# A change to a kernel

A Trainium2 kernel in Tile for eight cores. Each change is traced through the code before it is run; then its result is given, and at the end why.

## The inputs

From the reference program:

~~~python
kernel_name = 'mk_seq_preln_d1_jaxref_r8_d156d5'
~~~

The reference program's inputs, by name, type and shape, before any split over the cores:

~~~text
L0_attn_x: bfloat16 [8, 256, 128]
L0_attn_WQ: bfloat16 [1024, 128]
L0_attn_bQ: bfloat16 [1024]
L0_attn_WK: bfloat16 [1024, 128]
L0_attn_bK: bfloat16 [1024]
L0_attn_WV: bfloat16 [1024, 128]
L0_attn_bV: bfloat16 [1024]
L0_attn_WO: bfloat16 [128, 1024]
L0_attn_bO: bfloat16 [128]
L0_attn_Wg: bfloat16 [1024, 128]
L0_attn_bg: bfloat16 [1024]
L0_attn_alpha_logit: bfloat16 [16, 64]
L0_attn_ln_gamma: bfloat16 [128]
L0_attn_ln_beta: bfloat16 [128]
L0_ffn_W1: bfloat16 [8, 512, 128]
L0_ffn_W2: bfloat16 [8, 128, 512]
L0_ffn_Wr: bfloat16 [8, 128]
~~~

## The kernel

This version passes the check below.

~~~python
import concourse.bass as bass
from concourse import mybir
from concourse.masks import make_identity
BF = mybir.dt.bfloat16
F32 = mybir.dt.float32
I32 = mybir.dt.int32
AF = mybir.ActivationFunctionType
OP = mybir.AluOpType
CORES = ("core_a", "core_b", "hbm")
EPS = 1e-5
NT = 8
NG = 4
E, F = 8, 512
def input_shard_spec():
    return {"L0_attn_x": (CORES, None, None)}
def kernel(tc, ins, outs):
    nc = tc.nc
    with tc.sbuf_pool(name="sb", bufs=1) as sb, tc.psum_pool(name="ps", bufs=1) as ps:
        with tc.manual_schedule():
            body(tc, nc, ins, outs, sb, ps)
def body(tc, nc, ins, outs, sb, ps):
    V, S, G, P = nc.vector, nc.scalar, nc.gpsimd, nc.tensor
    out = outs[0]
    def tile(shape, dt, name):
        return sb.tile(shape, dt, name=name)
    def pproj(name, shape=(128, 2, 256), dt=F32):
        return ps.tile(list(shape), dt, name=name, tag="proj", bufs=3)
    x_sb = tile([128, 2, 128], BF, "x_sb")
    pk1 = tile([8, 128], BF, "pk1")
    pk2 = tile([10, 128], BF, "pk2")
    bias = tile([128, 2, 1024], BF, "bias")
    wr = tile([8, 128], BF, "wr")
    bvb = tile([128, 1024], BF, "bvb")
    bob = tile([128, 128], BF, "bob")
    wT = {n: tile([128, 1, 1024], BF, n + "T") for n in ("WQ", "WK", "WV", "Wg")}
    woT = tile([128, 8, 128], BF, "woT")
    w1T = tile([128, 1, E * F], BF, "w1T")
    w2T = tile([128, 4, E * 128], BF, "w2T")
    def row(n):
        return ins[n].rearrange("(o c) -> o c", o=1)
    def rows8(n):
        return ins[n].rearrange("(n p) -> n p", p=128)
    nc.sync.dma_start(out=x_sb[:], in_=ins["L0_attn_x"][0].rearrange("(j p) d -> p j d", p=128))
    nc.scalar.preload_act_table_set("natural_log_exp_and_others")
    nc.scalar.dma_start(out=pk1[:], in_=ins["L0_attn_alpha_logit"].rearrange("h i -> (h i)").rearrange("(n p) -> n p", p=128))
    nc.scalar.dma_start(out=pk2[8:9, :], in_=row("L0_attn_ln_gamma"))
    nc.scalar.dma_start(out=pk2[9:10, :], in_=row("L0_attn_ln_beta"))
    for n in ("WQ", "WK", "WV", "Wg"):
        nc.sync.dma_start_transpose(out=wT[n][:], in_=ins["L0_attn_" + n][:, :])
    nc.sync.dma_start_transpose(out=woT[:], in_=ins["L0_attn_WO"][:, :])
    nc.sync.dma_start_transpose(out=w1T[:], in_=ins["L0_ffn_W1"].rearrange("e f d -> (e f) d"))
    nc.sync.dma_start_transpose(out=w2T[:], in_=ins["L0_ffn_W2"].rearrange("e d f -> (e d) f"))
    KS = [tile([128, 2, 2304], BF, f"KS{i}") for i in range(3)]
    KL = tile([128, NT, 2, 128], BF, "KL")
    def zero(eng, ap):
        eng.memset(ap.bitcast(F32), 0.0)
    warm = tile([128, 512], BF, "warm")
    zero(V, warm[:])
    vb = tile([128, 2], F32, "vb")
    V.memset(vb[:, 0:1], EPS * EPS)
    V.memset(vb[:, 1:2], EPS)
    mhalf = tile([128, 1], F32, "mhalf")
    V.memset(mhalf[:], -0.5)
    ones = tile([128, 256], BF, "ones")
    V.memset(ones[:], 1.0)
    zero(V, bias[:, 0, :])
    zero(V, bias[:, 1, :])
    S.copy(KL[:, :, :, 64:128], warm[:, 0:64].unsqueeze(1).unsqueeze(1).to_broadcast([128, NT, 2, 64]))
    ident = tile([128, 128], BF, "ident")
    make_identity(nc, ident[:])
    G.dma_start(out=pk2[0:8, :], in_=rows8("L0_attn_bK"))
    iot = tile([128, 2, 72], F32, "iot")
    io8 = tile([128, 8], F32, "io8")
    G.iota(iot[:, 0, :], pattern=[[-1, 72]], base=8, channel_multiplier=0, allow_small_or_imprecise_dtypes=True)
    G.iota(iot[:, 1, :], pattern=[[1, 72]], base=-64, channel_multiplier=0, allow_small_or_imprecise_dtypes=True)
    G.dma_start(out=bias[0:1, 0, :], in_=row("L0_attn_bQ"))
    G.dma_start(out=bias[0:1, 1, :], in_=row("L0_attn_bg"))
    zero(G, KS[0][:].rearrange("p a b -> p (a b)"))
    G.dma_start(out=bvb[:], in_=row("L0_attn_bV").to_broadcast([128, 1024]))
    zero(G, KS[1][:].rearrange("p a b -> p (a b)"))
    zero(G, KS[2][:].rearrange("p a b -> p (a b)"))
    wps = ps.tile([128, 512], F32, name="wps", tag="S", bufs=2)
    for _ in range(5):
        P.matmul(wps[:], warm[:, 0:128], warm[:], start=True, stop=True)
    st = tile([128, 2, 6], F32, "st")
    mv = tile([128, 2, 2], F32, "mv")
    lnv = tile([128, 2, 2], F32, "lnv")
    rr = tile([128, 2, 2], F32, "rr")
    xn = tile([128, 2, 128], BF, "xn")
    gbf = tile([128, 2], F32, "gbf")
    lgf = tile([128, 8], F32, "lgf")
    nla = tile([128, 8], F32, "nla")
    xnT = tile([128, 256], BF, "xnT")
    bk = tile([128, 8], F32, "bk")
    wrT = tile([128, 8], BF, "wrT")
    arg = tile([128, 2, NT, 72], F32, "arg")
    EF = tile([128, 2, NT, 72], BF, "EF")
    a64 = tile([128, NT], BF, "a64")
    Et, Ft = EF[:, 0], EF[:, 1]
    def args(lo, hi):
        n = hi - lo
        V.tensor_tensor(out=arg[:, :, lo:hi], in0=nla[:, lo:hi].unsqueeze(1).unsqueeze(3).to_broadcast([128, 2, n, 72]),
                        in1=iot[:].unsqueeze(2).to_broadcast([128, 2, n, 72]), op=OP.mult)
    def exps(lo, hi):
        S.activation(EF[:, :, lo:hi], arg[:, :, lo:hi], AF.Exp)
    pk1T = pproj("pk1T", (128, 8), BF)
    P.transpose(pk1T[:], pk1[:], ident[0:8, 0:8])
    for j in range(2):
        V.bn_stats(out=st[:, j, :], in_=x_sb[:, j, :])
    for j in range(2):
        V.bn_aggr(out=mv[:, j, :], in_=st[:, j, :])
    V.tensor_scalar_max(lgf[:], pk1T[:], -9.7)
    S.activation(lnv[:, 0, :], mv[:, :, 1], AF.Ln, scale=1.0 + EPS, bias=vb[:, 0:1])
    S.activation(rr[:, 0, :], lnv[:, 0, :], AF.Exp, scale=-0.5)
    S.activation(nla[:], lgf[:], AF.Exp, scale=-1.0)
    S.activation(nla[:], nla[:], AF.Ln, bias=1.0)
    for _ in range(2):
        P.matmul(wps[:], warm[:, 0:128], warm[:], start=True, stop=True)
    pT = pproj("pT", (128, 256), BF)
    for j in range(2):
        V.tensor_scalar(out=xn[:, j, :], in0=x_sb[:, j, :], scalar1=mv[:, j, 0:1], scalar2=rr[:, 0, j:j + 1],
                        op0=OP.subtract, op1=OP.mult)
        P.transpose(pT[:, j * 128:(j + 1) * 128], xn[:, j, :], ident[:])
    pk2T = pproj("pk2T", (128, 10), BF)
    P.transpose(pk2T[:], pk2[:], ident[0:10, 0:10])
    args(0, 2)
    exps(0, 2)
    V.tensor_copy(gbf[:], pk2T[:, 8:10])
    V.tensor_scalar(out=xnT[:], in0=pT[:], scalar1=gbf[:, 0:1], scalar2=gbf[:, 1:2], op0=OP.mult, op1=OP.add)
    V.tensor_copy(bk[:], pk2T[:, 0:8])
    args(2, 8)
    S.activation(a64[:], nla[:], AF.Exp, scale=-64.0)
    S.activation(lnv[:, 1, :], mv[:, :, 1], AF.Ln, bias=vb[:, 1:2])
    S.activation(rr[:, 1, :], lnv[:, 1, :], AF.Exp, scale=-0.5)
    base = tile([128, 2, 128], F32, "base")
    xl = tile([128, 2, 128], F32, "xl")
    Qr = tile([128, NT, 256], BF, "Qr")
    Kr = tile([128, NT, 256], BF, "Kr")
    Gt = tile([128, NT, 256], BF, "Gt")
    Vt = tile([128, 2, 1024], BF, "Vt")
    QA = tile([128, NT, 128], BF, "QA")
    KA = tile([128, NT, 128], BF, "KA")
    QD = tile([128, NT, 256], BF, "QD")
    QL = tile([128, NT, 2, 64], BF, "QL")
    OG = tile([128, NT, 256], BF, "OG")
    A0 = tile([128, NT, 2, 128], BF, "A0")
    A1 = tile([128, NT, 2, 2, 128], BF, "A1")
    x1 = tile([128, 2, 128], F32, "x1")
    def residual():
        for j in range(2):
            G.tensor_scalar(out=xl[:, j, :], in0=x_sb[:, j, :], scalar1=mv[:, j, 0:1], scalar2=rr[:, 1, j:j + 1],
                            op0=OP.subtract, op1=OP.mult)
        G.tensor_tensor(out=base[:], in0=xl[:], in1=x_sb[:], op=OP.add)
        G.tensor_tensor(out=base[:], in0=base[:], in1=bob[:].unsqueeze(1).to_broadcast([128, 2, 128]), op=OP.add)
    def proj(n, g, dst, func, i=None):
        pp = pproj("pp")
        for u in range(2):
            k = 2 * g + u
            if i is not None:
                P.matmul(pp[:, u, :], bias[:, i, k * 128:(k + 1) * 128], ones[:], start=True, stop=False)
            P.matmul(pp[:, u, :], wT[n][:, 0, k * 128:(k + 1) * 128], xnT[:], start=i is None, stop=True)
        def evac():
            if i is not None:
                S.activation(dst[:, 2 * g:2 * g + 2, :], pp[:], func)
                return
            for u in range(2):
                k = 2 * g + u
                S.activation(dst[:, k, :], pp[:, u, :], func, bias=bk[:, k:k + 1])
        return evac
    def qk(g):
        e = [proj("WQ", g, Qr, AF.Copy, 0), proj("WK", g, Kr, AF.Identity)]
        return lambda: [f() for f in e]
    def vproj(g):
        pv = pproj("pv")
        c = slice(256 * g, 256 * g + 256)
        for j in range(2):
            P.matmul(pv[:, j, :], xnT[:, j * 128:(j + 1) * 128], wT["WV"][:, 0, c], start=True, stop=True)
        return lambda: V.tensor_tensor(out=Vt[:, :, c], in0=pv[:], in1=bvb[:, c].unsqueeze(1).to_broadcast([128, 2, 256]), op=OP.add)
    def gproj(g):
        return proj("Wg", g, Gt, AF.Silu, 1)
    def off(q, j):
        return 576 * q - 64 * (q % 2) + 128 * j
    def decay(g):
        a = slice(2 * g, 2 * g + 2)
        def bc(tab, lo, n, blocks):
            return tab[:, a, lo:lo + n].unsqueeze(2).to_broadcast([128, 2, blocks, n])
        V.tensor_tensor(out=QD[:, a, :].rearrange("p a (b t) -> p a b t", t=16),
                        in0=Qr[:, a, :].rearrange("p a (b t) -> p a b t", t=16), in1=bc(Et, 0, 16, 16), op=OP.mult)
        q64 = Qr[:, a, :].rearrange("p a (b h t) -> p a b h t", b=2, h=2)
        k64 = Kr[:, a, :].rearrange("p a (b h t) -> p a b h t", b=2, h=2)
        V.tensor_tensor(out=QL[:, a], in0=q64[:, :, :, 1, :], in1=bc(Et, 8, 64, 2), op=OP.mult)
        V.tensor_tensor(out=KL[:, a, :, 0:64], in0=k64[:, :, :, 0, :], in1=bc(Ft, 0, 64, 2), op=OP.mult)
        ks = KS[g % 3][:].rearrange("p a (q c) -> p a q c", q=4)
        kb = Kr[:, a, :].rearrange("p a (q t) -> p a q t", t=64)
        for j in range(4):
            n = 16 * (j + 1)
            V.tensor_tensor(out=ks[:, :, :, 128 * j:128 * j + n], in0=kb[:, :, :, 0:n], in1=bc(Ft, 56 - 16 * j, n, 4), op=OP.mult)
    def decayA(g):
        a = slice(2 * g, 2 * g + 2)
        far = a64[:, a].unsqueeze(2).to_broadcast([128, 2, 64])
        G.tensor_tensor(out=QA[:, a, 0:64], in0=Qr[:, a, 128:192], in1=Et[:, a, 8:72], op=OP.mult)
        G.tensor_tensor(out=KA[:, a, 64:128], in0=Kr[:, a, 64:128], in1=Ft[:, a, 0:64], op=OP.mult)
        G.tensor_tensor(out=QA[:, a, 64:128], in0=QL[:, a, 1, :], in1=far, op=OP.mult)
        G.tensor_tensor(out=KA[:, a, 0:64], in0=KL[:, a, 0, 0:64], in1=far, op=OP.mult)
    def smm(A, b, g, o0, w):
        def mm(u, hh, lhs, rhs, o, n, start):
            r = slice(64 * hh, 64 * hh + 64)
            o += u * w + o0
            P.matmul(A[:, hh, o:o + n], lhs(r), rhs(r), start=start, stop=True, skip_group_check=True)
        for u in range(2):
            p = 2 * g + u
            for half in range(2):
                if half:
                    for hh in range(2):
                        mm(u, hh, lambda r: KL[r, p, b, :], lambda r: QL[r, p, b, :], 64, 64, True)
                for j in range(4):
                    q = 2 * b + half
                    o = off(q, j)
                    t0 = 64 * half + 16 * j
                    for hh in range(2):
                        mm(u, hh, lambda r: KS[g % 3][r, u, o:o + 128], lambda r: QD[r, p, b * 128 + t0:b * 128 + t0 + 16], t0, 16, half == 0)
    def causal(a, pat):
        G.affine_select(out=a, in_=a, pattern=pat, compare_op=OP.is_ge, fill=0.0, base=0, channel_multiplier=-1)
    def s0(g):
        A = ps.tile([128, 2, 512], F32, name="A", tag="S", bufs=2)
        smm(A, 0, g, 0, 128)
        a = slice(2 * g, 2 * g + 2)
        def evac():
            S.copy(A0[:, a].rearrange("p u h t -> p h u t"), A[:, :, 0:256].rearrange("p h (u t) -> p h u t", u=2))
            causal(A0[:, a].rearrange("p u h t -> p (u h) t"), [[0, 4], [1, 128]])
        return evac
    def s1(g):
        A = ps.tile([128, 2, 512], F32, name="A", tag="S", bufs=2)
        a = slice(2 * g, 2 * g + 2)
        smm(A, 1, g, 256, 128)
        for u in range(2):
            p = 2 * g + u
            for hh in range(2):
                r = slice(64 * hh, 64 * hh + 64)
                P.matmul(A[:, hh, u * 128:u * 128 + 128], KA[r, p, :], QA[r, p, :], start=True, stop=True, skip_group_check=True)
        def evac():
            S.copy(A1[:, a, :, 1, :].rearrange("p u h t -> p h u t"), A[:, :, 256:512].rearrange("p h (u t) -> p h u t", u=2))
            causal(A1[:, a, :, 1, :], [[0, 2], [0, 2], [1, 128]])
            S.copy(A1[:, a, :, 0, :].rearrange("p u h t -> p h u t"), A[:, :, 0:256].rearrange("p h (u t) -> p h u t", u=2))
        return evac
    def av(g, halves=(0, 1)):
        O = ps.tile([128, 2, 2, 128], F32, name="O", tag="O", bufs=1)
        for b in halves:
            for u in range(2):
                p = 2 * g + u
                for s in range(b + 1):
                    for hh in range(2):
                        h = 2 * p + hh
                        rhs = A0[:, p, hh, :] if b == 0 else A1[:, p, hh, s, :]
                        P.matmul(O[64 * hh:64 * hh + 64, u, b, :], Vt[:, s, 64 * h:64 * h + 64], rhs, start=s == 0, stop=s == b, skip_group_check=True)
        a = slice(2 * g, 2 * g + 2)
        lo, hi = 128 * halves[0], 128 * halves[-1] + 128
        return lambda: V.tensor_tensor(out=OG[:, a, lo:hi], in0=O[:].rearrange("p u b t -> p u (b t)")[:, :, lo:hi], in1=Gt[:, a, lo:hi], op=OP.mult)
    st2 = tile([128, 2, 6], F32, "st2")
    mv2 = tile([128, 2, 2], F32, "mv2")
    ve = tile([128, 2], F32, "ve")
    r2 = tile([128, 2], F32, "r2")
    xn2 = tile([128, 2, 128], BF, "xn2")
    x2T = tile([128, 256], BF, "x2T")
    lgt = tile([128, 2, 8], F32, "lgt")
    m8 = tile([128, 2, 8], F32, "m8")
    i8 = tile([128, 2, 8], mybir.dt.uint32, "i8")
    i8f = tile([128, 2, 8], F32, "i8f")
    w12 = tile([128, 2, 2], F32, "w12")
    dl = tile([128, 2], F32, "dl")
    gate = tile([128, 2, 8], F32, "gate")
    g2 = tile([128, 2, 8], F32, "g2")
    hT = tile([128, 2, E, 4, 128], BF, "hT")
    mine = tile([128, 2, 128], BF, "mine")
    def wo(j):
        y = pproj("y", (128, 128))
        for p in range(NT):
            P.matmul(y[:], OG[:, p, j * 128:(j + 1) * 128], woT[:, p, :], start=p == 0, stop=p == NT - 1)
        V.tensor_tensor(out=x1[:, j, :], in0=y[:], in1=base[:, j, :], op=OP.add)
        V.bn_stats(out=st2[:, j, :], in_=x1[:, j, :])
        V.bn_aggr(out=mv2[:, j, :], in_=st2[:, j, :])
        V.tensor_scalar(out=ve[:, j:j + 1], in0=mv2[:, j, 1:2], scalar1=EPS, scalar2=None, op0=OP.add)
        G.tensor_tensor(out=r2[:, j:j + 1], in0=ve[:, j:j + 1], in1=mhalf[:], op=OP.pow)
    def ln2(j):
        V.tensor_scalar(out=xn2[:, j, :], in0=x1[:, j, :], scalar1=mv2[:, j, 0:1], scalar2=r2[:, j:j + 1],
                        op0=OP.subtract, op1=OP.mult)
        pT = pproj("pT2", (128, 128), BF)
        P.transpose(pT[:], xn2[:, j, :], ident[:])
        V.tensor_copy(x2T[:, j * 128:(j + 1) * 128], pT[:])
    def router(j):
        pl = pproj("pl", (128, 8))
        P.matmul(pl[:], x2T[:, j * 128:(j + 1) * 128], wrT[:], start=True, stop=True)
        V.tensor_copy(lgt[:, j, :], pl[:])
        V.max(out=m8[:, j, :], in_=lgt[:, j, :])
        V.max_index(out=i8[:, j, :], in_max=m8[:, j, :], in_values=lgt[:, j, :])
        V.tensor_tensor(out=dl[:, j:j + 1], in0=m8[:, j, 0:1], in1=m8[:, j, 1:2], op=OP.subtract)
        V.tensor_copy(i8f[:, j, :], i8[:, j, :])
        S.activation(dl[:, j:j + 1], dl[:, j:j + 1], AF.Tanh, scale=0.5)
        V.tensor_scalar(out=w12[:, j, 0:1], in0=dl[:, j:j + 1], scalar1=0.5, scalar2=0.5, op0=OP.mult, op1=OP.add)
        V.tensor_scalar(out=w12[:, j, 1:2], in0=dl[:, j:j + 1], scalar1=-0.5, scalar2=0.5, op0=OP.mult, op1=OP.add)
        V.tensor_scalar(out=gate[:, j, :], in0=io8[:], scalar1=i8f[:, j, 0:1], scalar2=w12[:, j, 0:1], op0=OP.is_equal, op1=OP.mult)
        V.tensor_scalar(out=g2[:, j, :], in0=io8[:], scalar1=i8f[:, j, 1:2], scalar2=w12[:, j, 1:2], op0=OP.is_equal, op1=OP.mult)
        V.tensor_tensor(out=gate[:, j, :], in0=gate[:, j, :], in1=g2[:, j, :], op=OP.add)
    def ffn1(j, q):
        ph = ps.tile([128, 2, 4, 128], F32, name="ph", tag="S", bufs=2)
        for u in range(2):
            e = 2 * q + u
            for k in range(4):
                P.matmul(ph[:, u, k, :], w1T[:, 0, e * F + k * 128:e * F + (k + 1) * 128], x2T[:, j * 128:(j + 1) * 128], start=True, stop=True)
        S.activation(hT[:, j, 2 * q:2 * q + 2], ph[:], AF.Silu)
    def ffn2(j, q):
        py = pproj("py", (128, 2, 128))
        for u in range(2):
            e = 2 * q + u
            for k in range(4):
                P.matmul(py[:, u, :], hT[:, j, e, k, :], w2T[:, k, e * 128:(e + 1) * 128], start=k == 0, stop=k == 3)
        for u in range(2):
            e = 2 * q + u
            V.scalar_tensor_tensor(out=(mine if e == E - 1 else x1)[:, j, :], in0=py[:, u, :], scalar=gate[:, j, e:e + 1], in1=x1[:, j, :],
                                   op0=OP.mult, op1=OP.add)
    every = tile([64, 2, 8, 2, 128], BF, "every")
    def exchange(j):
        with tc.collective(replica_groups=[list(range(8))], shared_outs=[every[:, j]], sems=1) as cc:
            (recv,) = cc.sems
            inc = cc.remote_dma_broadcast_einops(every[:, j], mine[:, j, :], remote_sem=recv, repeat="R (q s) f -> S q R s f", sizes={"s": 2})
            cc.wait_inc(recv, inc, acquire=[every[:, j]])
        nc.sync.dma_start(out=out[:, j * 128:(j + 1) * 128, :].rearrange("r (q s) d -> q r (s d)", s=2), in_=every[:, j].rearrange("q r s d -> q r (s d)"))
    def routerw():
        G.dma_start(out=wr[:], in_=ins["L0_ffn_Wr"][:, :])
        G.dma_start(out=bob[:], in_=row("L0_attn_bO").to_broadcast([128, 128]))
        G.iota(io8[:], pattern=[[1, 8]], base=0, channel_multiplier=0, allow_small_or_imprecise_dtypes=True)
    def routerw2():
        wrp = pproj("wrp", (128, 8), BF)
        P.transpose(wrp[:], wr[:], ident[0:8, 0:8])
        V.tensor_copy(wrT[:], wrp[:])
    q = [None] * NG
    vv = [None] * NG
    ge = [None] * NG
    q[0] = qk(0)
    q[0]()
    q[1] = qk(1)
    decay(0)
    exps(2, 8)
    q[1]()
    decayA(0)
    vv[0] = vproj(0)
    a0, a1 = s0(0), s1(0)
    vv[0]()
    decay(1)
    q[2] = qk(2)
    a0()
    a1()
    decayA(1)
    vv[1] = vproj(1)
    vv[1]()
    q[2]()
    ge[0] = gproj(0)
    a0, a1 = s0(1), s1(1)
    decay(2)
    ge[0]()
    o = av(0)
    o()
    a0()
    a1()
    decayA(2)
    routerw()
    q[3] = qk(3)
    vv[2] = vproj(2)
    q[3]()
    vv[2]()
    ge[1] = gproj(1)
    ge[1]()
    a0, a1 = s0(2), s1(2)
    decay(3)
    o = av(1)
    o()
    a0()
    a1()
    decayA(3)
    vv[3] = vproj(3)
    vv[3]()
    ge[2] = gproj(2)
    ge[2]()
    ge[3] = gproj(3)
    a0, a1 = s0(3), s1(3)
    ge[3]()
    a0()
    residual()
    a1()
    o = av(2)
    o()
    routerw2()
    o = av(3, (0,))
    o()
    wo(0)
    o = av(3, (1,))
    o()
    ln2(0)
    wo(1)
    ffn1(0, 0)
    router(0)
    ffn1(0, 1)
    ffn2(0, 0)
    ln2(1)
    ffn1(0, 2)
    ffn2(0, 1)
    router(1)
    ffn1(0, 3)
    ffn2(0, 2)
    ffn1(1, 0)
    ffn2(0, 3)
    exchange(0)
    ffn1(1, 1)
    ffn2(1, 0)
    ffn1(1, 2)
    ffn2(1, 1)
    ffn1(1, 3)
    ffn2(1, 2)
    ffn2(1, 3)
    exchange(1)
~~~

## The check

Each version is built for the chip and then run in the instruction-level simulator with its race detector on. The run must end, and the outputs must be finite and agree with the reference within bounds. A version can fail by a data race, a semaphore race, a deadlock, NaN or inf, wrong values, a read of memory that it has not written, or a refusal by the build. The simulator fills memory that was never written with NaN and refuses most reads of bytes that still belong to an earlier tile. Tile gives a tile its slot at its first write; tiles of one tag take their slots in the order in which the code first writes them, while other ready work may be reordered; a deadlock over slots is found when the kernel is built.

## Change 1, to the kernel above

~~~diff
--- before.py
+++ after.py
@@ -50,7 +50,7 @@
     nc.sync.dma_start_transpose(out=woT[:], in_=ins["L0_attn_WO"][:, :])
     nc.sync.dma_start_transpose(out=w1T[:], in_=ins["L0_ffn_W1"].rearrange("e f d -> (e f) d"))
     nc.sync.dma_start_transpose(out=w2T[:], in_=ins["L0_ffn_W2"].rearrange("e d f -> (e d) f"))
-    KS = [tile([128, 2, 2304], BF, f"KS{i}") for i in range(3)]
+    KS = [tile([128, 2, 2304], BF, f"KS{i}") for i in range(2)]
     KL = tile([128, NT, 2, 128], BF, "KL")
     def zero(eng, ap):
         eng.memset(ap.bitcast(F32), 0.0)
@@ -78,7 +78,6 @@
     zero(G, KS[0][:].rearrange("p a b -> p (a b)"))
     G.dma_start(out=bvb[:], in_=row("L0_attn_bV").to_broadcast([128, 1024]))
     zero(G, KS[1][:].rearrange("p a b -> p (a b)"))
-    zero(G, KS[2][:].rearrange("p a b -> p (a b)"))
     wps = ps.tile([128, 512], F32, name="wps", tag="S", bufs=2)
     for _ in range(5):
         P.matmul(wps[:], warm[:, 0:128], warm[:], start=True, stop=True)
@@ -116,17 +115,17 @@
     S.activation(nla[:], nla[:], AF.Ln, bias=1.0)
     for _ in range(2):
         P.matmul(wps[:], warm[:, 0:128], warm[:], start=True, stop=True)
+    pk2T = pproj("pk2T", (128, 10), BF)
+    P.transpose(pk2T[:], pk2[:], ident[0:10, 0:10])
     pT = pproj("pT", (128, 256), BF)
     for j in range(2):
         V.tensor_scalar(out=xn[:, j, :], in0=x_sb[:, j, :], scalar1=mv[:, j, 0:1], scalar2=rr[:, 0, j:j + 1],
                         op0=OP.subtract, op1=OP.mult)
         P.transpose(pT[:, j * 128:(j + 1) * 128], xn[:, j, :], ident[:])
-    pk2T = pproj("pk2T", (128, 10), BF)
-    P.transpose(pk2T[:], pk2[:], ident[0:10, 0:10])
+    V.tensor_copy(gbf[:], pk2T[:, 8:10])
+    V.tensor_scalar(out=xnT[:], in0=pT[:], scalar1=gbf[:, 0:1], scalar2=gbf[:, 1:2], op0=OP.mult, op1=OP.add)
     args(0, 2)
     exps(0, 2)
-    V.tensor_copy(gbf[:], pk2T[:, 8:10])
-    V.tensor_scalar(out=xnT[:], in0=pT[:], scalar1=gbf[:, 0:1], scalar2=gbf[:, 1:2], op0=OP.mult, op1=OP.add)
     V.tensor_copy(bk[:], pk2T[:, 0:8])
     args(2, 8)
     S.activation(a64[:], nla[:], AF.Exp, scale=-64.0)
@@ -146,12 +145,14 @@
     A0 = tile([128, NT, 2, 128], BF, "A0")
     A1 = tile([128, NT, 2, 2, 128], BF, "A1")
     x1 = tile([128, 2, 128], F32, "x1")
+    sc = tile([128, 2, 2], F32, "sc")
     def residual():
+        V.tensor_scalar(out=sc[:, 0, :], in0=rr[:, 1, :], scalar1=1.0, scalar2=None, op0=OP.add)
+        V.scalar_tensor_tensor(out=sc[:, 1, :], in0=mv[:, :, 0], scalar=-1.0, in1=rr[:, 1, :], op0=OP.mult, op1=OP.mult)
         for j in range(2):
-            G.tensor_scalar(out=xl[:, j, :], in0=x_sb[:, j, :], scalar1=mv[:, j, 0:1], scalar2=rr[:, 1, j:j + 1],
-                            op0=OP.subtract, op1=OP.mult)
-        G.tensor_tensor(out=base[:], in0=xl[:], in1=x_sb[:], op=OP.add)
-        G.tensor_tensor(out=base[:], in0=base[:], in1=bob[:].unsqueeze(1).to_broadcast([128, 2, 128]), op=OP.add)
+            V.tensor_scalar(out=xl[:, j, :], in0=x_sb[:, j, :], scalar1=sc[:, 0, j:j + 1], scalar2=sc[:, 1, j:j + 1],
+                            op0=OP.mult, op1=OP.add)
+        G.tensor_tensor(out=base[:], in0=xl[:], in1=bob[:].unsqueeze(1).to_broadcast([128, 2, 128]), op=OP.add)
     def proj(n, g, dst, func, i=None):
         pp = pproj("pp")
         for u in range(2):
@@ -190,7 +191,7 @@
         k64 = Kr[:, a, :].rearrange("p a (b h t) -> p a b h t", b=2, h=2)
         V.tensor_tensor(out=QL[:, a], in0=q64[:, :, :, 1, :], in1=bc(Et, 8, 64, 2), op=OP.mult)
         V.tensor_tensor(out=KL[:, a, :, 0:64], in0=k64[:, :, :, 0, :], in1=bc(Ft, 0, 64, 2), op=OP.mult)
-        ks = KS[g % 3][:].rearrange("p a (q c) -> p a q c", q=4)
+        ks = KS[g % 2][:].rearrange("p a (q c) -> p a q c", q=4)
         kb = Kr[:, a, :].rearrange("p a (q t) -> p a q t", t=64)
         for j in range(4):
             n = 16 * (j + 1)
@@ -218,7 +219,7 @@
                     o = off(q, j)
                     t0 = 64 * half + 16 * j
                     for hh in range(2):
-                        mm(u, hh, lambda r: KS[g % 3][r, u, o:o + 128], lambda r: QD[r, p, b * 128 + t0:b * 128 + t0 + 16], t0, 16, half == 0)
+                        mm(u, hh, lambda r: KS[g % 2][r, u, o:o + 128], lambda r: QD[r, p, b * 128 + t0:b * 128 + t0 + 16], t0, 16, half == 0)
     def causal(a, pat):
         G.affine_select(out=a, in_=a, pattern=pat, compare_op=OP.is_ge, fill=0.0, base=0, channel_multiplier=-1)
     def s0(g):
@@ -279,11 +280,11 @@
         V.tensor_tensor(out=x1[:, j, :], in0=y[:], in1=base[:, j, :], op=OP.add)
         V.bn_stats(out=st2[:, j, :], in_=x1[:, j, :])
         V.bn_aggr(out=mv2[:, j, :], in_=st2[:, j, :])
-        V.tensor_scalar(out=ve[:, j:j + 1], in0=mv2[:, j, 1:2], scalar1=EPS, scalar2=None, op0=OP.add)
-        G.tensor_tensor(out=r2[:, j:j + 1], in0=ve[:, j:j + 1], in1=mhalf[:], op=OP.pow)
+        G.tensor_scalar(out=r2[:, j:j + 1], in0=mv2[:, j, 1:2], scalar1=EPS, scalar2=-0.5, op0=OP.add, op1=OP.pow)
     def ln2(j):
         V.tensor_scalar(out=xn2[:, j, :], in0=x1[:, j, :], scalar1=mv2[:, j, 0:1], scalar2=r2[:, j:j + 1],
                         op0=OP.subtract, op1=OP.mult)
+    def ln2t(j):
         pT = pproj("pT2", (128, 128), BF)
         P.transpose(pT[:], xn2[:, j, :], ident[:])
         V.tensor_copy(x2T[:, j * 128:(j + 1) * 128], pT[:])
@@ -295,6 +296,7 @@
         V.max_index(out=i8[:, j, :], in_max=m8[:, j, :], in_values=lgt[:, j, :])
         V.tensor_tensor(out=dl[:, j:j + 1], in0=m8[:, j, 0:1], in1=m8[:, j, 1:2], op=OP.subtract)
         V.tensor_copy(i8f[:, j, :], i8[:, j, :])
+    def gates(j):
         S.activation(dl[:, j:j + 1], dl[:, j:j + 1], AF.Tanh, scale=0.5)
         V.tensor_scalar(out=w12[:, j, 0:1], in0=dl[:, j:j + 1], scalar1=0.5, scalar2=0.5, op0=OP.mult, op1=OP.add)
         V.tensor_scalar(out=w12[:, j, 1:2], in0=dl[:, j:j + 1], scalar1=-0.5, scalar2=0.5, op0=OP.mult, op1=OP.add)
@@ -314,6 +316,8 @@
             e = 2 * q + u
             for k in range(4):
                 P.matmul(py[:, u, :], hT[:, j, e, k, :], w2T[:, k, e * 128:(e + 1) * 128], start=k == 0, stop=k == 3)
+        if j == 0 and q == 0:
+            ln2(1)
         for u in range(2):
             e = 2 * q + u
             V.scalar_tensor_tensor(out=(mine if e == E - 1 else x1)[:, j, :], in0=py[:, u, :], scalar=gate[:, j, e:e + 1], in1=x1[:, j, :],
@@ -352,18 +356,19 @@
     a1()
     decayA(1)
     vv[1] = vproj(1)
+    routerw()
     vv[1]()
     q[2]()
     ge[0] = gproj(0)
     a0, a1 = s0(1), s1(1)
     decay(2)
+    residual()
     ge[0]()
     o = av(0)
     o()
     a0()
     a1()
     decayA(2)
-    routerw()
     q[3] = qk(3)
     vv[2] = vproj(2)
     q[3]()
@@ -381,14 +386,13 @@
     vv[3]()
     ge[2] = gproj(2)
     ge[2]()
+    o = av(2)
+    a0, a1 = s0(3), s1(3)
+    o()
+    a0()
     ge[3] = gproj(3)
-    a0, a1 = s0(3), s1(3)
     ge[3]()
-    a0()
-    residual()
     a1()
-    o = av(2)
-    o()
     routerw2()
     o = av(3, (0,))
     o()
@@ -396,17 +400,20 @@
     o = av(3, (1,))
     o()
     ln2(0)
+    ln2t(0)
     wo(1)
     ffn1(0, 0)
     router(0)
     ffn1(0, 1)
+    gates(0)
     ffn2(0, 0)
-    ln2(1)
     ffn1(0, 2)
+    ln2t(1)
     ffn2(0, 1)
+    ffn1(0, 3)
     router(1)
-    ffn1(0, 3)
     ffn2(0, 2)
+    gates(1)
     ffn1(1, 0)
     ffn2(0, 3)
     exchange(0)
~~~

### Trace

1. Hunks in diff order.
 - `KS` goes from three tiles to two, and the `KS[2]` zeroing on G goes.
 - In tag "proj", `pk2T` now precedes `pT`; on V, `gbf` and `xnT` now precede `args(0, 2)`.
 - New tile `sc` [128,2,2] F32; `residual()` is rewritten with `xl` on V and one G add left.
 - `decay` and `smm` index `KS[g % 2]`.
 - `wo`: V add plus G `tensor_tensor` pow becomes one G `tensor_scalar` with add, pow.
 - `ln2` splits into `ln2`/`ln2t`, `router` into `router`/`gates`; `ffn2(0,0)` calls `ln2(1)` after its matmuls.
 - Calls move: `routerw()` into group 1, `residual()` after `decay(2)`, `av(2)` before `s0(3), s1(3)`, `ge[3]` after `a0()`, and the tail is reordered.

2. KS rotation. Does a decay overwrite a tile whose matmuls are still to be written in the code?
 - `decay(0)` writes KS[0], read by `s0(0), s1(0)`. `decay(1)` writes KS[1], read by `s0(1), s1(1)`.
 - `decay(2)` writes KS[0]; its call stands after `s0(0), s1(0)`, so it carries a write-after-read wait on those matmuls. PE reaches them without needing `decay(2)`.
 - `decay(3)` writes KS[1] after `s0(1), s1(1)` and before `s0(3), s1(3)`. At that point `s0(2), s1(2)` read KS[0].
 - No group reads a tile holding another group's data.

3. Zeros in a reused KS. Every group writes columns 576q+128j .. +16(j+1), the same set.
 - For q=0, j=3 the window is 384..512, written 384..448, zero beyond.
 - For q=1, j=0 the offset is 576-64=512: columns 512..576 are never written by decay and 576..592 are.
 - For q=3, j=3 the offset is 1728-64+384=2048, ending 2176, with data 2112..2176. The window's first half, 2048..2112, follows the j=2 run 1984..2032, so it is zero.
 - Both tiles keep their G memset, and the earlier group's data is fully overwritten.

4. Start-up. Allocation order in "proj" is `pk1T`, `pk2T`, `pT`, then two tiles of `qk(0)`.
 - `pk2` rows 0..7 come from the G DMA, rows 8 and 9 from S DMAs, all written earlier in the code. PE may stall on them, but none waits for PE.
 - The first `pp` waits for `tensor_scalar_max` on `pk1T`. The second waits for the `xnT` read of `pT`, and the first `qk(1)` tile for the last reader of `pk2T`, `V.tensor_copy(bk[:], pk2T[:, 0:8])`. V reaches it after `args(0, 2)`, which needs `nla` from S and `iot` from G; neither depends on `qk(0)`.
 - `gbf` is written before `xnT` reads it. No cycle.

5. `residual()` algebra. `sc[:,0]` = r+1 and `sc[:,1]` = (mean * -1) * r. Then `xl` = x(1+r) - mean·r = (x-mean)r + x, which is the old `xl` plus x. `base` adds `bob` once. Equal up to fp32 rounding.
 - Legality: `mv[:, :, 0]` and `rr[:, 1, :]` are both [128,2]; every SBUF input starts at partition 0, so the different-quadrant hazard in the Trainium skill (VectorE: DVE Perf Modes) does not arise. The two pointer scalars are both F32, so they share a dtype, as that skill requires.
 - Could V read `sc` stale behind its own write? The skill warns that the drain does not cover such a read. The dependency is an ordinary tile access, for which the semaphore is generated; `mv` and `rr` likewise.

6. Is `bob` written before the moved `residual()`? `routerw()` now stands before `vv[1]()`, and `residual()` after `decay(2)`. The bob DMA precedes the G add in code, and `rr[:, 1, :]` was written by S long before. `io8` and `wr` are only written earlier; readers remain in the tail. G waits for V `xl`; V waits there only for S results. No loop.

7. `G.tensor_scalar(... scalar1=EPS, scalar2=-0.5, op0=OP.add, op1=OP.pow)`. Input `mv2[:, j, 1:2]` is SBUF F32, output `r2` SBUF F32, so GpSimd touches no PSUM. The value is (var+EPS)^-0.5, as before. Is pow with an immediate legal here? The passing code uses pow on G in `tensor_tensor` form and `tensor_scalar` on G with other ops; the Trainium skill does not say more. That leaves a small risk. `ve` is now never touched and `mhalf` never read; neither makes a read of unwritten bytes.

8. `av(2)` moved. It reads `A0`, `A1` of pairs 4,5, evacuated by `a0()`, `a1()` of group 2 before `decayA(3)`; `Vt` columns 512..767 from `vproj(2)`; its evacuation reads `Gt[4:6]`, written by `ge[2]()` just above. Tag "O" has one slot; `av(1)`'s `o()` stands earlier, so it is free. `av(3, (0,))` then waits for this `o()`, already written.
 - Tag "S": `s0(3), s1(3)` take the slots of `s0(2), s1(2)`, whose evacuations were written earlier. `s1(3)` needs `KA`, `QA` from `decayA(3)`, also earlier.
 - `ge[3]` allocates one "proj" tile after `a0()` and evacuates at once; `av(3)` follows `ge[3]()`.
 - Banks: proj 3×1, S 2×2, O 1, total 8 as before.

9. Tail "proj" order: y0, pT2(0), y1, pl(0), py(0,0), pT2(1), py(0,1), pl(1), py(0,2), py(0,3). With three slots each waits for the tile three back.
 - py(0,0) waits for pT2(0), copied in `ln2t(0)`. pT2(1) waits for y1, read in `wo(1)`. py(0,1) waits for pl(0), copied in `router(0)`.
 - pl(1) waits for py(0,0), read by V after `gates(0)`; those gates need `dl`, which S finishes after `ffn1(0,1)`'s Silu. py(0,2) waits for pT2(1), copied.
 - Every release stands before the waiting tile.

10. Names in the tail. `gates(0)` writes `gate[:, 0]` before `ffn2(0, 0)`; `gates(1)` stands before `ffn2(1, 0)`.
 - `ln2(1)` runs inside `ffn2(0, 0)`, after `wo(1)` has written `x1[:, 1]`, `mv2`, `r2`, and before `ln2t(1)` transposes `xn2[:, 1]`. The x1 updates there touch j=0 only.
 - `router(1)` and `ffn1(1, 0)` read `x2T` columns 128..255 after `ln2t(1)`.
 - `ffn2(0,2)` reads `hT` of q=2 from `ffn1(0, 2)`, and `ffn2(0,3)` that of `ffn1(0, 3)`. "S" slots for ph are evacuated inside `ffn1`.
 - `exchange(0)` still follows `ffn2(0, 3)`, which writes `mine[:, 0]`; its waits are unchanged.

11. SBUF shrinks by one 9216-byte KS row and gains 32 bytes for `sc`; no space issue.

12. Weighing. No fault was found. The riskiest new access is `decay(2)` rewriting KS[0]; it is closed by `s0(0), s1(0)` standing before it, with a tracked write-after-read. What remains is the builder's view of the immediate pow on G and of the unused `ve`. The forecast is a pass.

Verdict before the run: it passes the check (chance of passing: 88 in 100).

### Result

The version was refused by the build.

~~~text
AssertionError: tensor_scalar on nc.gpsimd: op0=add and op1=pow must each be one of bypass, add, subtract, mult, max, min, is_equal, is_gt, is_ge, is_le, is_lt, the Pool engine's TENSOR_SCALAR op set (neuron-cc: NCC_IXCG966 "Instruction engine check failed (Pool)"; a bit-vector op pair is a Vector-engine-only form there, NCC_IBIR766). not_equal and the bit-vector ops run on nc.vector.tensor_scalar; divide, pow, mod and abs_max on neither engine's tensor_scalar
~~~

## Trying a fix

Step 7 of the trace already raised this point: it asked whether pow with an immediate is legal on G and left it as a small risk. The message settles it: the new `G.tensor_scalar` in `wo` has op0=add, op1=pow, and pow is outside the Pool TENSOR_SCALAR set, on `nc.vector` too. The earlier `ve` and `mhalf` pair supplies the same value.

~~~diff
--- before.py
+++ after.py
@@ -281,5 +281,6 @@
         V.bn_stats(out=st2[:, j, :], in_=x1[:, j, :])
         V.bn_aggr(out=mv2[:, j, :], in_=st2[:, j, :])
-        G.tensor_scalar(out=r2[:, j:j + 1], in0=mv2[:, j, 1:2], scalar1=EPS, scalar2=-0.5, op0=OP.add, op1=OP.pow)
+        V.tensor_scalar(out=ve[:, j:j + 1], in0=mv2[:, j, 1:2], scalar1=EPS, scalar2=None, op0=OP.add)
+        G.tensor_tensor(out=r2[:, j:j + 1], in0=ve[:, j:j + 1], in1=mhalf[:], op=OP.pow)
     def ln2(j):
         V.tensor_scalar(out=xn2[:, j, :], in0=x1[:, j, :], scalar1=mv2[:, j, 0:1], scalar2=r2[:, j:j + 1],
~~~

The two lines are those of the passing kernel: V adds EPS, and G raises to `mhalf` by `tensor_tensor`. `ve` and `mhalf` are still allocated and `mhalf` is still set, so space and counts stay. The build stopped here, so a fault in the reordered tail, the two-tile `KS` rotation or the moved `residual()` could still show; slots and write orders recounted there hold, which makes a pass likely. Chance of passing: 88 in 100.

The patched version passed the check.

The run confirms that the refused instruction was the only thing that kept change 1 from passing the check; the patched version was not run on a chip. The patch cures the fault for the check. It gives up the fold of two instructions into one in `wo`, so `ve`, `mhalf` and the V add are in use again. The rest of change 1 stays; no run tested its hunks one by one.

## Why change 1 failed

The rule comes from the message: what a GpSimd `tensor_scalar` accepts is decided for each of its two ops, by instruction form and engine. The operands, their memory and the order of calls play no part, and the first call, `wo(0)`, already meets the assertion. Before the change these lines were protected because `pow` ran in a G `tensor_tensor`, with its exponent read from a tile filled by `V.memset(mhalf[:], -0.5)`, and `EPS` was added by a separate V instruction.

On a chip. The build refuses this version, so no program exists and nothing reaches a chip.

The trace in hindsight. Step 7 quoted the refused line and asked the right question, "Is pow with an immediate legal here?", then left it as "a small risk". Its support was `pow` on G as a `tensor_tensor`, and `tensor_scalar` on G with other ops. Neither shows that `pow` is legal in a `tensor_scalar`, because the permitted ops belong to an instruction form on an engine. The framing as an immediate question also missed the point: the message objects to the op, not to the scalar.

The printed code held a warning. The kernel before the change paid for a `mhalf` tile, its memset and a separate V add to reach `pow` through `tensor_tensor`, a detour that a legal fused form would make pointless. That was a hint and no proof; certainty needed the message.

Step 12 named the KS[0] reuse as the riskiest new access and listed this line only among what remained. The patched version passed with that reuse in place.

To carry over. When a change fuses two instructions into one `tensor_scalar`, check each op against what that instruction form accepts on that engine; `pow` being accepted in a GpSimd `tensor_tensor` does not show that `tensor_scalar` takes it. A helper tile such as `mhalf`, present only to feed the older form, is a sign that the fused form may be refused.
